# A change to a kernel

A Trainium2 kernel in raw Bass. Each change is traced through the code before it is run; then its result is given, and at the end why.

## The inputs

From the reference program:

~~~python
kernel_name = 'mk_lm_tower_d4_tok_ids512_r4_46eee4'
~~~

The reference program's inputs, by name, type and shape:

~~~text
x: int32 [2, 1024]
L0_tok_feature_table: float32 [121, 37]
L0_tok_special_embed: float32 [4, 128]
L0_tok_W1: float32 [37, 64]
L0_tok_b1: float32 [64]
L0_tok_W2: float32 [64, 128]
L0_tok_b2: float32 [128]
L0_attn_Wq: float32 [128, 128]
L0_attn_bq: float32 [128]
L0_attn_Wk: float32 [128, 128]
L0_attn_bk: float32 [128]
L0_attn_Wv: float32 [128, 128]
L0_attn_bv: float32 [128]
L0_ffn_fc1_w: float32 [512, 128]
L0_ffn_fc1_b: float32 [512]
L0_ffn_fc2_w: float32 [64, 512]
L0_ffn_fc2_b: float32 [64]
L1_attn_w_attn: float32 [128, 1544]
L1_attn_w_proj: float32 [512, 128]
L1_ffn_ln_g: float32 [128]
L1_ffn_ln_b: float32 [128]
L1_ffn_w_r: float32 [8, 128]
L1_ffn_b_r: float32 [8]
L1_ffn_W1: float32 [8, 128, 512]
L1_ffn_b1: float32 [8, 512]
L1_ffn_W2: float32 [8, 512, 128]
L1_ffn_b2: float32 [8, 128]
L2_attn_w_qkv: float32 [384, 128]
L2_attn_w_proj: float32 [128, 128]
L2_attn_b_proj: float32 [128]
L2_ffn_pos_w: float32 [128, 1, 3]
L2_ffn_pos_b: float32 [128]
L2_ffn_qkv_w: float32 [384, 128]
L2_ffn_qkv_b: float32 [384]
L2_ffn_wo_w: float32 [128, 128]
L2_ffn_wo_b: float32 [128]
L3_attn_Lambda_re: float32 [64]
L3_attn_Lambda_im: float32 [64]
L3_attn_B: float32 [64, 128, 2]
L3_attn_C: float32 [128, 64, 2]
L3_attn_D: float32 [128]
L3_attn_log_step: float32 [64]
L3_ffn_gate_w: float32 [128, 16]
L3_ffn_gate_b: float32 [16]
L3_ffn_shared_w1: float32 [128, 192]
L3_ffn_shared_b1: float32 [192]
L3_ffn_shared_w2: float32 [96, 128]
L3_ffn_shared_b2: float32 [128]
L3_ffn_shared_act: float32 [5]
L3_ffn_expert_w1: float32 [16, 128, 192]
L3_ffn_expert_b1: float32 [16, 192]
L3_ffn_expert_w2: float32 [16, 96, 128]
L3_ffn_expert_b2: float32 [16, 128]
L3_ffn_expert_act: float32 [16, 5]
~~~

## The kernel

This version passes the check below. Parts that the changes do not touch are left out, as marked.

~~~python
from contextlib import ExitStack
import numpy as np
import concourse.bass as bass
from concourse import mybir
F32 = mybir.dt.float32
I32 = mybir.dt.int32
ACT = mybir.ActivationFunctionType
ALU = mybir.AluOpType
AX = mybir.AxisListType
P = 128
D = 128
B = 2
S = 1024
N = B * S
TILES = N // P
CH = S // P
BF16 = mybir.dt.bfloat16
VOC = 121
EPS = 1e-5
BANK = 512
BIG = 1.0e30
FROM = 1
def signals(nc, m, prefix):
    def sem(name):
        m.signals.append(nc.alloc_semaphore(prefix + name))
        return m.signals[-1]
    return sem
def recycle(nc, m, w):
    nc.clear_and_free_semaphores(m.signals)
    m.signals = []
    nc.all_engine_barrier()
class Core:
    pass
def row(ap1d):
    return ap1d.rearrange("(a d) -> a d", a=1)
def col(ap1d):
# ... lines 37 to 43 stand in the diff
    out["ident"] = np.eye(P, dtype=np.float32)
    half, pos = D // 2, np.linspace(0.0, 1.0, D, dtype=np.float32) * np.float32(D // 2 - 1)
    i0 = np.clip(np.floor(pos).astype(np.int32), 0, half - 2)
    w = pos - i0.astype(np.float32)
    up = np.zeros((D, half), np.float32)
# ... lines 49 to 54 left out
    div = np.float32(2.0 * np.pi) / np.power(np.float32(S), np.arange(0, RET_D, 2, dtype=np.float32) / np.float32(RET_D))
    ang = np.arange(S, dtype=np.float32)[:, None] * div[None, :].astype(np.float32)
    freq = (np.arange(P) % RET_D) // 2
    out["ropecos"] = np.cos(ang).T[freq].astype(np.float32)
# ... lines 59 to 68 stand in the diff
        small = ctx.enter_context(nc.sbuf_tensor(f"{name}_small", [P, 8, TILES], F32))
        ps = ctx.enter_context(nc.psum_tensor(f"{name}_ps", [P, 4, BANK], F32))
        sem = signals(nc, m, f"{name}_")
        chain, var_ready, rstd_ready, normed, turned = (sem(x) for x in ("chain", "var_ready", "rstd_ready", "normed", "turned"))
# ... lines 73 to 75 left out
        block = ctx.enter_context(nc.Block())
        @block.vector
        def _(dve):
# ... lines 79 to 93 left out
            for t in range(TILES):
                if t % HALF == 0:
                    dve.wait_ge(rstd_ready, t // HALF + 1)
                dve.tensor_scalar(dst[:, t, :], src[:, t, :], mean[:, t:t + 1], rstd[:, t:t + 1],
                                  ALU.subtract, ALU.mult).then_inc(normed, 1)
        @block.gpsimd
        def _(pool):
            for k, of in enumerate(halves):
                pool.wait_ge(var_ready, k + 1)
                pool.tensor_tensor(rstd[:, of], small[:, 4, of], m.neghalf[:, of], ALU.pow).then_inc(rstd_ready, 1)
# ... lines 104 to 106 left out
        def _(pe):
            for t in range(TILES):
                pe.wait_ge(normed, t + 1)
                ins = pe.transpose(ps[:, t // 4, (t % 4) * P:(t % 4 + 1) * P], dst[:, t, :], m.ident)
                if t % 4 == 3:
                    ins.then_inc(turned, 1)
        @block.scalar
        def _(act):
            for g in range(TILES // 4):
                act.wait_ge(turned, g + 1)
                out = dstT[:, g * BANK:(g + 1) * BANK]
                if gain is None:
                    act.activation(out, ps[:, g, :], ACT.Copy)
                else:
                    act.activation(out, ps[:, g, :], ACT.Identity, bias=shift, scale=gain)
def load_stage(nc, m, w):
    with ExitStack() as ctx:
        def raw(name, shape, dt=F32):
            return ctx.enter_context(nc.sbuf_tensor(f"raw_{name}", shape, dt))
        sem = signals(nc, m, "")
# ... lines 127 to 156 left out
        jobs = [(raw_qkv0[:, c, :], m.wqkv0[:, c, :]) for c in range(3)]
# ... lines 158 to 167 left out
        block = ctx.enter_context(nc.Block())
        @block.scalar
        def _(act):
            for i, (_, dst) in enumerate(jobs):
                act.wait_ge(turned, i + 1)
                r, c = dst.shape
                act.activation(dst, ps[0:r, i % 8, 0:c], ACT.Copy).then_inc(copied, 1)
# ... lines 175 to 184 left out
def stage_l0_tables(nc, m, w):
    with ExitStack() as ctx:
        def sb(name, shape, dt=F32):
            return ctx.enter_context(nc.sbuf_tensor(f"l0_{name}", shape, dt))
        sem = signals(nc, m, "l0_")
        featT, hid = sb("featT", [37, VOC]), sb("hid", [64, VOC])
        gelu, emb, emb_n = sb("gelu", [VOC, D]), sb("emb", [VOC, D]), sb("emb_n", [VOC, D])
# ... lines 192 to 207 left out
        pe_step, act_step, dve_step, pool_step, special = (sem(x) for x in ("pe", "act", "dve", "pool", "special"))
        v_ones = sem("v_ones")
        SC = float(D) ** -0.5
        block = ctx.enter_context(nc.Block())
# ... lines 212 to 263 left out
        def _(sp):
            sp.wait_ge(dve_step, 1)
            sp.dma_start(emb[0:1, :], w["L0_tok_special_embed"][0:1, :]).then_inc(special, 16)
            sp.dma_start(emb[107:110, :], w["L0_tok_special_embed"][1:4, :]).then_inc(special, 16)
# ... lines 268 to 285 left out
            def link(ins):
                steps[0] += 1
                ins.then_inc(dve_step, 1)
                dve.wait_ge(dve_step, steps[0])
# ... lines 290 to 329 left out
def stage_l0_ffn(nc, m, w):
    NP = N // 2
    with ExitStack() as ctx:
        def sb(name, shape, dt=F32):
            return ctx.enter_context(nc.sbuf_tensor(f"l0f_{name}", shape, dt))
        sem = signals(nc, m, "l0f_")
        sT, hid = sb("sT", [P, NP]), sb("hid", [P, 4, NP])
# ... lines 337 to 344 left out
        hid_ready, hid_done, out_ready, out_done, dup = (sem(x) for x in ("hid_ready", "hid_done", "out_ready", "out_done", "dup"))
        change_ready, change_done = sem("change_ready"), sem("change_done")
        block = ctx.enter_context(nc.Block())
# ... lines 348 to 409 left out
        def sb(name, shape, dt=F32):
            return ctx.enter_context(nc.sbuf_tensor(f"l1_{name}", shape, dt))
# ... lines 412 to 418 left out
        r.pick = sb("pick", [P, RET_H, P], BF16)
# ... lines 420 to 425 left out
        def sb(name, shape, dt=F32):
            return ctx.enter_context(nc.sbuf_tensor(f"l1g_{name}", shape, dt))
        sem = signals(nc, m, "l1g_")
        x, u, w1, lw = (sb(k, [P, TILES * RET_H]) for k in ("x", "u", "w1", "lw"))
        spread = sb("spread", [P, TILES, SPLIT])
        LT, rest = sb("LT", [SPLIT, N]), sb("rest", [SPLIT, N])
        rows = sb("rows", [P, RET_H])
# ... lines 433 to 436 left out
        gates_ready, dve_step, act_step, pe_step = sem("gates_ready"), sem("dve_step"), sem("act_step"), sem("pe_step")
        v_ready, v_done, v_ones = sem("v_ready"), sem("v_done"), sem("v_ones")
        swapped, split_step = sem("swapped"), sem("split_step")
        block = ctx.enter_context(nc.Block())
# ... lines 441 to 506 left out
            def link(ins):
                steps[0] += 1
                ins.then_inc(dve_step, 1)
                dve.wait_ge(dve_step, steps[0])
# ... lines 511 to 555 left out
def l1_heads(nc, m, r):
# ... lines 557 to 560 left out
    with ExitStack() as ctx:
        def sb(name, shape, dt=F32):
            return ctx.enter_context(nc.sbuf_tensor(f"l1h_{name}", shape, dt))
        sem = signals(nc, m, "l1h_")
# ... lines 565 to 585 left out
        block = ctx.enter_context(nc.Block())
# ... lines 587 to 692 left out
        def _(dve):
# ... lines 694 to 696 left out
            with dve.Fori(0, B) as b:
# ... lines 698 to 771 left out
                for g in range(CH // 2):
                    yjob = 4 * RET_H + g
                    dve.wait_ge(y_filled, FROM + b * YJOBS + yjob + 1)
                    hh = m.h[:, bass.ds(b * CH + 2 * g, 2), :]
# ... lines 776 to 831 left out
def router(nc, m, r, name, E, wrT, extra):
    G = E + extra
    with ExitStack() as ctx:
        def sb(x, shape, dt=F32):
            return ctx.enter_context(nc.sbuf_tensor(f"{name}_{x}", shape, dt))
        sem = signals(nc, m, f"{name}_")
        lg, left, pick, kept = (sb(x, [P, TILES, E]) for x in ("lg", "left", "pick", "kept"))
        mx = sb("mx", [P, 3, TILES])
        ps_l = ctx.enter_context(nc.psum_tensor(f"{name}_ps_l", [P, BANK], F32))
        logits, exps, dve_step = sem("logits"), sem("exps"), sem("dve_step")
        block = ctx.enter_context(nc.Block())
        @block.tensor
        def _(pe):
            pe.wait_ge(r.s_router, r.n_router)
            pe.matmul(ps_l[:, 0:TILES * E].rearrange("p (t e) -> p t e", e=E), m.one[0:1, :],
                      r.b_r[:, :].unsqueeze(1).broadcast_to([1, TILES, E]), start=True, stop=False)
            for t in range(TILES):
                ins = pe.matmul(ps_l[:, t * E:(t + 1) * E], r.hT[:, t * P:(t + 1) * P], wrT, start=False, stop=(t == TILES - 1))
            ins.then_inc(logits, 1)
        @block.scalar
        def _(act):
            act.wait_ge(dve_step, 7)
            act.activation(r.gates[:, :, 0:E], lg[:, :, :], ACT.Exp).then_inc(exps, 1)
        @block.vector
        def _(dve):
            steps = [0]
            def link(ins):
                steps[0] += 1
                ins.then_inc(dve_step, 1)
                dve.wait_ge(dve_step, steps[0])
            def wide(x):
                return x.unsqueeze(2).broadcast_to([P, TILES, E])
            def take(k):
# ... lines 865 to 868 left out
                link(dve.tensor_tensor(pick[:, :, :], pick[:, :, :], wide(mx[:, 2, :]), ALU.is_equal))
            order = m.order[:, 16 - E:16].unsqueeze(1).broadcast_to([P, TILES, E])
            dve.wait_ge(logits, 1)
            link(dve.tensor_copy(left[:, :, :].rearrange("p t e -> p (t e)"), ps_l[:, 0:TILES * E]))
# ... lines 873 to 880 stand in the diff
            link(dve.tensor_reduce(mx[:, 0, :], r.gates[:, :, 0:E], AX.X, ALU.add))
            link(dve.reciprocal(mx[:, 0, :], mx[:, 0, :]))
            link(dve.tensor_tensor(r.gates[:, :, 0:E], r.gates[:, :, 0:E], wide(mx[:, 0, :]), ALU.mult))
# ... lines 884 to 1003 stand in the diff
            return ctx.enter_context(nc.sbuf_tensor(f"l1f_{name}", shape, dt))
# ... lines 1005 to 1010 stand in the diff
        with nc.Block() as block:
            @block.sync
            def _(sp):
                sp.dma_start(r.b_r[:, :], row(w["L1_ffn_b_r"])).then_inc(r.s_router, 16)
                sp.dma_start(r.ln_g[:, :], col(w["L1_ffn_ln_g"]), allow_slow_non_contiguous=True).then_inc(r.s_router, 16)
                sp.dma_start(r.ln_b[:, :], col(w["L1_ffn_ln_b"]), allow_slow_non_contiguous=True).then_inc(r.s_router, 16)
                sp.wait_ge(r.s_router, 48)
# ... lines 1018 to 1023 stand in the diff
    GROUPS = TILES // 4
    with ExitStack() as ctx:
        def sb(name, shape, dt=F32):
            return ctx.enter_context(nc.sbuf_tensor(f"l2_{name}", shape, dt))
        sem = signals(nc, m, "l2_")
# ... lines 1029 to 1032 left out
            def _(sp):
                sp.dma_start(b_proj[:, :], row(w["L2_attn_b_proj"])).then_inc(bias_in, 16)
# ... lines 1035 to 1045 left out
        ps_t = ctx.enter_context(nc.psum_tensor("l2_ps_t", [P, BANK], F32))
        ps_y = ctx.enter_context(nc.psum_tensor("l2_ps_y", [P, 2, BANK], F32))
        qkv_ready, qkv_in, qk_ready, qk_used, av_ready, dve_step, exps, normed, av_done = (
            sem(x) for x in ("qkv_ready", "qkv_in", "qk_ready", "qk_used", "av_ready", "dve_step", "exps", "normed", "av_done"))
        o_ready, o_turned, oT_in, spread, y_in, regrouped, yT_in, out_ready, out_used = (
            sem(x) for x in ("o_ready", "o_turned", "oT_in", "spread", "y_in", "regrouped", "yT_in", "out_ready", "out_used"))
        block = ctx.enter_context(nc.Block())
# ... lines 1053 to 1202 left out
        def sb(name, shape, dt=F32):
            return ctx.enter_context(nc.sbuf_tensor(f"t_{name}", shape, dt))
# ... lines 1205 to 1214 left out
        def sb(name, shape, dt=F32):
            return ctx.enter_context(nc.sbuf_tensor(f"tp_{name}", shape, dt))
        sem = signals(nc, m, "tp_")
# ... lines 1218 to 1220 left out
        ps_b = ctx.enter_context(nc.psum_tensor("tp_ps_b", [P, BANK], F32))
        loaded, dve_step, pool_step, v_ready, v_done, b_ready = (
            sem(x) for x in ("loaded", "dve_step", "pool_step", "v_ready", "v_done", "b_ready"))
        block = ctx.enter_context(nc.Block())
        @block.sync
        def _(sp):
            sp.dma_start(posw[:, :], w["L2_ffn_pos_w"].rearrange("d a k -> d (a k)")).then_inc(loaded, 16)
            sp.dma_start(posb[:, :], col(w["L2_ffn_pos_b"]), allow_slow_non_contiguous=True).then_inc(loaded, 16)
            sp.dma_start(r.qkvb[:, :], row(w["L2_ffn_qkv_b"])).then_inc(loaded, 16)
            sp.dma_start(r.wo_b[:, :], row(w["L2_ffn_wo_b"])).then_inc(loaded, 16)
            sp.wait_ge(loaded, 64)
# ... lines 1232 to 1256 left out
        def _(act):
            for t in range(CH):
                act.wait_ge(v_ready, t + 1)
                act.activation(r.v[:, t, :, 0:TW], ps_v[:, t % 2, 0:D].rearrange("p (h d) -> p h d", h=TH), ACT.Copy).then_inc(v_done, 1)
# ... lines 1261 to 1263 left out
            def link(ins):
                steps[0] += 1
                ins.then_inc(dve_step, 1)
                dve.wait_ge(dve_step, steps[0])
# ... lines 1268 to 1277 left out
def topk_attend(nc, m, r):
    SC = float(D) ** -0.5
# ... lines 1280 to 1283 left out
        def sb(name, shape, dt=F32):
            return ctx.enter_context(nc.sbuf_tensor(f"ta_{name}", shape, dt))
        sem = signals(nc, m, "ta_")
# ... lines 1287 to 1297 left out
        ps_t = ctx.enter_context(nc.psum_tensor("ta_ps_t", [P, S], F32))
# ... lines 1299 to 1303 left out
        s_ready, s_free, first_out, left_ready, left_exp, kept, turned, exT_in = (
            sem(x) for x in ("s_ready", "s_free", "first_out", "left_ready", "left_exp", "kept", "turned", "exT_in"))
# ... lines 1306 to 1308 left out
        block = ctx.enter_context(nc.Block())
# ... lines 1310 to 1418 left out
            def turn(at, i):
                act.wait_ge(turned, at.item0 + (i + 1))
                act.activation(exT[:, i % 2, :, :].rearrange("p j q -> p (j q)"), ps_t[:, :], ACT.Copy).then_inc(exT_in, 1)
# ... lines 1422 to 1531 left out
    def sb(name, shape, dt=F32):
        return ctx.enter_context(nc.sbuf_tensor(f"l3_{name}", shape, dt))
    r = Core()
    r.w1, r.w2, r.v1, r.v2, r.dd = (sb(x, [P, P]) for x in ("w1", "w2", "v1", "v2", "dd"))
# ... lines 1536 to 1543 left out
        def sb(name, shape, dt=F32):
            return ctx.enter_context(nc.sbuf_tensor(f"l3p_{name}", shape, dt))
        small = sb("small", [P, 32])
        r.B, r.C, r.D = sb("B", [ST, D, 2]), sb("C", [P, ST, 2]), sb("D", [P, 1])
# ... lines 1548 to 1555 left out
        ps_b = ctx.enter_context(nc.psum_tensor("l3p_ps_b", [P, BANK], F32))
        ps_c = ctx.enter_context(nc.psum_tensor("l3p_ps_c", [P, BANK], F32))
        sem = signals(nc, m, "l3p_")
        dve_step, act_step, outs, turned, x_ready = (sem(k) for k in ("dve_step", "act_step", "outs", "turned", "x_ready"))
# ... lines 1560 to 1562 left out
        ROUND = 12582912.0
        PI_BELOW = 3.1415925
        block = ctx.enter_context(nc.Block())
# ... lines 1566 to 1616 left out
            def link(ins):
                steps[0] += 1
                ins.then_inc(dve_step, 1)
                dve.wait_ge(dve_step, steps[0])
# ... lines 1621 to 1662 left out
def ssm_run(nc, m, r):
    JOBS = N // BANK
    with ExitStack() as ctx:
        def sb(name, shape, dt=F32):
            return ctx.enter_context(nc.sbuf_tensor(f"l3r_{name}", shape, dt))
        sem = signals(nc, m, "l3r_")
# ... lines 1669 to 1673 left out
        bu_ready, bu_used, z_ready, y_ready, u_ready, v_ready, out_ready, out_used = (
            sem(k) for k in ("bu_ready", "bu_used", "z_ready", "y_ready", "u_ready", "v_ready", "out_ready", "out_used"))
        block = ctx.enter_context(nc.Block())
        @block.tensor
        def _(pe):
            def drive(j):
# ... lines 1680 to 1682 left out
                pe.matmul(ps_2[:, j % 2, :], r.w2[:, :], m.xnT[:, j * BANK:(j + 1) * BANK], start=True, stop=True).then_inc(bu_ready, 1)
# ... lines 1684 to 1698 left out
        def _(dve):
            def add(j):
                dve.wait_ge(out_ready, j + 1)
                hh = m.h[:, 4 * j:4 * j + 4, :]
                dve.tensor_tensor(hh, hh, ps_o[:, j % 2, :].rearrange("p (t d) -> p t d", t=4), ALU.add).then_inc(out_used, 1)
            for j in range(JOBS):
# ... lines 1705 to 1712 left out
                dve.tensor_tensor_scan(y[:, j, :], r.fade[:, 0:1].broadcast_to([P, BANK]), z[:, k, :], start, ALU.mult, ALU.add)\
                   .then_inc(y_ready, 1)
                dve.wait_ge(y_ready, j + 1)
# ... lines 1716 to 1722 left out
        def _(pool):
            for j in range(JOBS):
                k, c = j % 2, slice((j % 2) * BANK, (j % 2 + 1) * BANK)
                pool.wait_ge(y_ready, j + 1)
                if j >= 2:
                    pool.wait_ge(out_ready, j - 1)
                pool.tensor_tensor(v[:, k, :], y[:, j, :], r.sin[:, c], ALU.mult).then_inc(v_ready, 1)
L3_E, L3_I = 16, 96
def stage_l3_ffn(nc, m, w):
    G = L3_E + 1
    with ExitStack() as ctx:
# ... lines 1734 to 1740 stand in the diff
        r.clamp = sb("clamp", [P, G, 2])
        r.limit = sb("limit", [P, 2, 2, G])
        r.b2_dram, r.b2_shared = w["L3_ffn_expert_b2"], row(w["L3_ffn_shared_b2"])
        sem = signals(nc, m, "l3f_")
        r.s_router, r.n_router = sem("router"), 32
        r.s_par, r.n_par = sem("par"), 64
        with nc.Block() as block:
            @block.sync
            def _(sp):
                sp.dma_start(r.gate_w[:, :], w["L3_ffn_gate_w"]).then_inc(r.s_router, 16)
                sp.dma_start(r.b_r[:, :], row(w["L3_ffn_gate_b"])).then_inc(r.s_router, 16)
                sp.dma_start(r.raw_act[:, 0:L3_E, :], w["L3_ffn_expert_act"].rearrange("(o e) a -> o e a", o=1)
                             .broadcast_to([P, L3_E, 5])).then_inc(r.s_par, 16)
                sp.dma_start(r.raw_act[:, L3_E, :], row(w["L3_ffn_shared_act"]).broadcast_to([P, 5])).then_inc(r.s_par, 16)
                sp.dma_start(r.raw_b1[0:L3_E, :], w["L3_ffn_expert_b1"]).then_inc(r.s_par, 16)
                sp.dma_start(r.raw_b1[L3_E:G, :], row(w["L3_ffn_shared_b1"])).then_inc(r.s_par, 16)
# ... lines 1757 to 1760 left out
def l3_expert_scalars(nc, m, r):
    G = L3_E + 1
    with ExitStack() as ctx:
        size, ex = (ctx.enter_context(nc.sbuf_tensor(f"l3s_{x}", [P, G, 2], F32)) for x in ("size", "ex"))
        ps = ctx.enter_context(nc.psum_tensor("l3s_ps", [P, BANK], F32))
        sem = signals(nc, m, "l3s_")
        turned, dve_step, act_step = (sem(x) for x in ("turned", "dve_step", "act_step"))
        block = ctx.enter_context(nc.Block())
        @block.tensor
        def _(pe):
            pe.wait_ge(r.s_par, r.n_par)
            pairs = r.raw_b1[:, :].rearrange("e (i two) -> e i two", two=2)
            for k in range(2):
                ins = pe.transpose(ps[0:L3_I, k * G:(k + 1) * G], pairs[:, :, k], m.ident[0:G, 0:G])
            ins.then_inc(turned, 1)
        @block.scalar
        def _(act):
            act.wait_ge(dve_step, 1)
            act.activation(ex[:, :, :], size[:, :, :], ACT.Exp, scale=-1.0).then_inc(act_step, 1)
            act.wait_ge(dve_step, 2)
            act.activation(ex[:, :, :], ex[:, :, :], ACT.Ln).then_inc(act_step, 1)
        @block.vector
        def _(dve):
            steps = [0]
            def link(ins):
                steps[0] += 1
                ins.then_inc(dve_step, 1)
                dve.wait_ge(dve_step, steps[0])
# ... lines 1789 to 1803 left out
def l3_experts(nc, m, r, w):
    G, GROUPS = L3_E + 1, 4
    UNITS = 2 * GROUPS
    LOOPS = L3_E // 2
    with ExitStack() as ctx:
        def sb(name, shape, dt=F32):
            return ctx.enter_context(nc.sbuf_tensor(f"l3e_{name}", shape, dt))
        sem = signals(nc, m, "l3e_")
        w1, w2 = sb("w1", [P, 2, 2 * L3_I]), sb("w2", [L3_I, 2, D])
        gate, sig, up_, te = (sb(x, [L3_I, GROUPS, BANK]) for x in ("gate", "sig", "up", "te"))
        gT, b2 = sb("gT", [G, N]), sb("b2", [G, D])
        prime = sb("prime", [P, 1])
        ps_g = ctx.enter_context(nc.psum_tensor("l3e_ps_g", [P, 2, BANK], F32))
        ps_u = ctx.enter_context(nc.psum_tensor("l3e_ps_u", [P, 2, BANK], F32))
        ps_d = ctx.enter_context(nc.psum_tensor("l3e_ps_d", [P, 2, BANK], F32))
        w1_in, w2_in = [sem("w1_in0"), sem("w1_in1")], [sem("w2_in0"), sem("w2_in1")]
        g_ready, u_ready, g_out, u_out, clipped, sig_ready, t1_ready, te_ready, down_ready, down_free = (
            sem(k) for k in ("g_ready", "u_ready", "g_out", "u_out", "clipped", "sig_ready", "t1_ready", "te_ready",
                             "down_ready", "down_free"))
        b2_in, gates_turned, gates_in, bias_ready, bias_added = (
            sem(x) for x in ("b2_in", "gates_turned", "gates_in", "bias_ready", "bias_added"))
        gates_scaled = sem("gates_scaled")
        gates_banks = [ps_g[0:G, 0, :], ps_g[0:G, 1, :], ps_u[0:G, 0, :], ps_u[0:G, 1, :]]
        block = ctx.enter_context(nc.Block())
        @block.sync
        def _(sp):
            def load(k, w1_src, w2_src, units):
                sp.wait_ge(u_ready, FROM + units)
                sp.dma_start(w1[:, k, :], w1_src).then_inc(w1_in[k], 16)
                sp.wait_ge(down_ready, FROM + units)
                sp.dma_start(w2[:, k, :], w2_src).then_inc(w2_in[k], 16)
# ... lines 1835 to 1933 left out
        def _(dve):
# ... lines 1935 to 1941 left out
            def add(it, u):
                g, n, e = u % GROUPS, it * UNITS + u, it * 2 + u // GROUPS
                dve.wait_ge(down_free, n + 1)
                dve.wait_ge(down_ready, FROM + n + 1)
                for t in range(4):
                    hh = m.h[:, 4 * g + t, :]
                    ins = dve.scalar_tensor_tensor(hh, ps_d[:, u % 2, t * P:(t + 1) * P], r.gates[:, 4 * g + t, bass.ds(e, 1)], hh,
                                                   ALU.mult, ALU.add)
                ins.then_inc(down_free, 1)
            dve.wait_ge(gates_turned, 4)
            dve.tensor_tensor(r.gates[:, :, :], r.gates[:, :, :], r.raw_act[:, :, 1].unsqueeze(1).broadcast_to([P, TILES, G]),
                              ALU.mult).then_inc(gates_scaled, 1)
            for g in range(4):
                dve.wait_ge(bias_ready, g + 1)
                hh = m.h[:, 4 * g:4 * g + 4, :]
                dve.tensor_tensor(hh, hh, ps_d[:, g % 2, :].rearrange("p (t d) -> p t d", t=4), ALU.add).then_inc(bias_added, 1)
            dve.wait_ge(gates_scaled, 1)
            dve.wait_ge(bias_added, 4)
            dve.sem_inc(down_free, 2)
            for u in range(3):
                clip(0, u)
            with dve.Fori(0, LOOPS) as it:
                for u in range(UNITS):
                    clip(it, u + 3)
                    add(it, u)
# ... lines 1967 to 1972 stand in the diff
    m.consts = sb("consts", [P, sum(CONST_COLS.values())])
    at, part = 0, {}
    for name, width in CONST_COLS.items():
        part[name] = m.consts[:, at:at + width]
# ... lines 1977 to 1983 stand in the diff
    m.w1f, m.fc1_b, m.fc2_b = sb("w1f", [P, 512]), sb("fc1_b", [P, 4]), sb("fc2_b", [1, 64])
    m.wqkv2, m.wproj2, m.wqkv3, m.wo = sb("wqkv2", [P, 3, D]), sb("wproj2", [P, D]), sb("wqkv3", [P, 3, D]), sb("wo", [P, D])
    m.wrT = sb("wrT", [P, 8])
    m.w_attn, m.w_proj1 = sb("w_attn", [P, 3 * HD + RET_H]), sb("w_proj1", [P, 4, D])
# ... lines 1988 to 1991 left out
    def sb(name, shape, dt=F32):
        return ctx.enter_context(nc.sbuf_tensor(name, shape, dt))
# ... lines 1994 to 2001 left out
def tower(nc, w, out, l0=stage_l0, stages=(stage_l1_attn, stage_l1_ffn, recycle, stage_l2_attn, stage_l2_ffn, recycle,
                                           stage_l3_attn, stage_l3_ffn)):
    with ExitStack() as ctx:
        m = Core()
        m.signals = []
# ... lines 2007 to 2017 left out
                def _(pool):
                    pool.memset(m.neghalf[:, :], -0.5)
            load_stage(nc, m, w)
            l0(nc, m, w)
        for stage in stages:
            stage(nc, m, w)
        with nc.semaphore("stored") as stored, nc.Block() as block:
            @block.sync
            def _(sp):
                sp.dma_start(out.rearrange("b (t p) d -> p (b t) d", p=P), m.h[:, :, :]).then_inc(stored, 16)
                sp.wait_ge(stored, 16)
# ... lines 2029 to 2041 left out
~~~

## The check

Each version is built for the chip and then run in the instruction-level simulator with its race detector on. The run must end, and the outputs must be finite and agree with the reference within bounds. A version can fail by a data race, a semaphore race, a deadlock, NaN or inf, wrong values, a read of memory that it has not written, or a refusal by the build. The simulator fills memory that was never written with NaN and refuses most reads of bytes that still belong to an earlier tile. The race detector takes semaphore waits and drains, with what follows from them, as order. Queue order serves between TensorE's matmuls and transposes, except in the row-tile case below; on another engine it does not order a compute instruction's write after an earlier compute instruction's read, whatever the distance. It also counts as data races, when nothing orders them, two engines on one PSUM bank and 32-partition quadrant, reads included; two matmuls from different row tiles of one tiling mode into one bank and quadrant; and two Pool instructions in which different Q7 cores both read or both write the same 16 partitions, the cores being counted from each operand's start partition. A wait on an engine's compute instruction covers its earlier compute instructions. Most reads of SBUF or PSUM bytes last written under another tensor's name are refused, padding included.

## Change 1, to the kernel above

~~~diff
--- before.py
+++ after.py
@@ -37,7 +37,7 @@
     return ap1d.rearrange("(d a) -> d a", a=1)
 RET_H, RET_D = 8, 64
 CONST_COLS = {"ident": 128, "interp": 128, "pairmean": 128, "one": 128, "pid": 1, "quarter": 4, "order": 16,
-              "expand": 256, "ropecos": S, "ropesin": S}
+              "expand": 256, "before": 128, "firsts": 32, "ropecos": S, "ropesin": S}
 FIRST_CONSTS = sum(CONST_COLS.values()) - 2 * S
 def constants():
     out = {}
@@ -59,10 +59,13 @@
     out["ropesin"] = np.sin(ang).T[freq].astype(np.float32)
     tok = np.arange(2 * P).reshape(1, 2, P)
     out["expand"] = (np.arange(P).reshape(P, 1, 1) == tok // 2).astype(np.float32).reshape(P, 256)
+    out["before"] = np.triu(np.ones((P, P), np.float32), 1)
+    out["firsts"] = np.broadcast_to(np.arange(32, dtype=np.float32) * P, (P, 32))
     out["pid"] = np.arange(P, dtype=np.float32)[:, None]
     out["quarter"] = (np.arange(P)[:, None] // 32 == np.arange(4)[None, :]).astype(np.float32)
     out["order"] = np.broadcast_to(np.arange(16, 0, -1, dtype=np.float32), (P, 16))
     return np.ascontiguousarray(np.concatenate([out[k] for k in CONST_COLS], axis=1), dtype=np.float32)
+L1_BLOCKS = 23
 def layernorm(nc, m, name, src, dst, dstT, gain=None, shift=None):
     with ExitStack() as ctx:
         stats = ctx.enter_context(nc.sbuf_tensor(f"{name}_stats", [P, TILES, 6], F32))
@@ -873,8 +876,12 @@
             take(0)
             link(dve.tensor_tensor(lg[:, :, :], left[:, :, :], wide(mx[:, 0, :]), ALU.subtract))
             dve.tensor_copy(kept[:, :, :], pick[:, :, :])
+            if r.picks is not None:
+                dve.tensor_copy(r.picks[:, 0, :, :], pick[:, :, :])
             link(dve.scalar_tensor_tensor(left[:, :, :], pick[:, :, :], -BIG, left[:, :, :], ALU.mult, ALU.add))
             take(1)
+            if r.picks is not None:
+                dve.tensor_copy(r.picks[:, 1, :, :], pick[:, :, :])
             link(dve.tensor_tensor(kept[:, :, :], kept[:, :, :], pick[:, :, :], ALU.add))
             dve.wait_ge(exps, 1)
             link(dve.tensor_tensor(r.gates[:, :, 0:E], r.gates[:, :, 0:E], kept[:, :, :], ALU.mult))
@@ -884,120 +891,214 @@
             if extra:
                 dve.memset(r.gates[:, :, E:G], 1.0)
 def l1_experts(nc, m, r):
-    E, GROUPS = 8, 4
-    UNITS = 2 * GROUPS
-    LOOPS = E // 2
+    E, NB = 8, L1_BLOCKS
+    ALL = B * NB
+    STAGES = 3
     with ExitStack() as ctx:
         def sb(name, shape, dt=F32):
             return ctx.enter_context(nc.sbuf_tensor(f"l1e_{name}", shape, dt))
         sem = signals(nc, m, "l1e_")
-        w1, w2, b1 = sb("w1", [P, 2, 512]), sb("w2", [P, 2, 4, D]), sb("b1", [P, 2, 4])
+        w1 = sb("w1", [P, STAGES, 512])
+        w2_all, b1_all = sb("w2_all", [P, E, 4 * D]), sb("b1_all", [P, E, 4])
+        w2, b1 = sb("w2", [P, STAGES, 4 * D]), sb("b1", [P, STAGES, 4])
         gT, b2 = sb("gT", [E, N]), sb("b2", [E, D])
-        hid = sb("hid", [P, 2, 4, BANK])
+        x, xT = sb("x", [P, 4, D]), sb("xT", [P, 2, P])
+        pre, hid = sb("pre", [P, 2, 4, P]), sb("hid", [P, 2, 4, P])
+        y = sb("y", [P, 4, D])
+        back = sb("back", [P, B, CH, 2, D])
         prime = sb("prime", [P, 1])
-        ps_u = ctx.enter_context(nc.psum_tensor("l1e_ps_u", [P, 4, BANK], F32))
+        rows_dram = nc.dram_tensor("l1e_rows", (ALL * P, D), F32).ap()
+        outs_dram = nc.dram_tensor("l1e_outs", (ALL * P, D), F32).ap()
+        ps_x = ctx.enter_context(nc.psum_tensor("l1e_ps_x", [P, 2, BANK], F32))
+        ps_u = ctx.enter_context(nc.psum_tensor("l1e_ps_u", [P, 2, BANK], F32))
         ps_d = ctx.enter_context(nc.psum_tensor("l1e_ps_d", [P, 2, BANK], F32))
-        w1_in, w2_in = [sem("w1_in0"), sem("w1_in1")], [sem("w2_in0"), sem("w2_in1")]
-        up_ready, hid_ready, down_ready, down_free = sem("up_ready"), sem("hid_ready"), sem("down_ready"), sem("down_free")
-        b2_in, gates_turned, gates_in, bias_ready, bias_added = (
-            sem(x) for x in ("b2_in", "gates_turned", "gates_in", "bias_ready", "bias_added"))
-        xn_added = sem("xn_added")
+        ps_b = ctx.enter_context(nc.psum_tensor("l1e_ps_b", [P, 2, BANK], F32))
+        w1_in = [sem(f"w1_in{k}") for k in range(STAGES)]
+        x_in = [sem(f"x_in{k}") for k in range(4)]
+        scattered, stored = [sem(f"scattered{b}") for b in range(B)], [sem(f"stored{b}") for b in range(B)]
+        gathered = [[sem(f"gathered{b}_{g}") for g in range(4)] for b in range(B)]
+        w2_in, b2_in, w2_staged = sem("w2_in"), sem("b2_in"), sem("w2_staged")
+        x_turned, xT_ready, up_ready, pre_ready, hid_ready, down_ready, y_ready = (
+            sem(k) for k in ("x_turned", "xT_ready", "up_ready", "pre_ready", "hid_ready", "down_ready", "y_ready"))
+        gates_turned, gates_in, bias_ready, bias_added, xn_added = (
+            sem(k) for k in ("gates_turned", "gates_in", "bias_ready", "bias_added", "xn_added"))
+        h_step = sem("h_step")
         block = ctx.enter_context(nc.Block())
         @block.sync
         def _(sp):
-            def load(k, e, units):
-                sp.wait_ge(up_ready, FROM + units * 4)
-                sp.wait_ge(hid_ready, FROM + units * 4)
-                sp.dma_start(w1[:, k, :], r.W1_dram[bass.ds(e, 1), :, :].rearrange("e p f -> p (e f)")).then_inc(w1_in[k], 16)
-                sp.dma_start(b1[:, k, :], r.b1_dram[bass.ds(e, 1), :].rearrange("e (c p) -> p (e c)", p=P),
-                             allow_slow_non_contiguous=True).then_inc(w1_in[k], 16)
-                sp.wait_ge(down_ready, FROM + units)
-                sp.dma_start(w2[:, k, :, :], r.W2_dram[bass.ds(e, 1), :, :].rearrange("e (c p) d -> p (e c) d", p=P)).then_inc(w2_in[k], 16)
-            load(0, 0, 0)
+            def load(n):
+                e = sp.value_load(r.owner[0:1, n // NB, n % NB:n % NB + 1], min_val=0, max_val=E - 1)
+                if n >= STAGES:
+                    sp.wait_ge(up_ready, n - STAGES + 1)
+                sp.dma_start(w1[:, n % STAGES, :], r.W1_dram[bass.ds(e, 1), :, :].rearrange("e p f -> p (e f)")).then_inc(w1_in[n % STAGES], 16)
+            def rows(n):
+                if n % NB == 0:
+                    sp.wait_ge(scattered[n // NB], 16 * 2 * CH)
+                if n >= 4:
+                    sp.wait_ge(x_turned, n - 3)
+                sp.dma_start(x[:, n % 4, :], rows_dram[n * P:(n + 1) * P, :]).then_inc(x_in[n % 4], 16)
+            def store(n):
+                sp.wait_ge(y_ready, n + 1)
+                sp.dma_start(outs_dram[n * P:(n + 1) * P, :], y[:, n % 4, :]).then_inc(stored[n // NB], 16)
+            sp.dma_start(w2_all[:, :, :].rearrange("p e (c d) -> p e c d", c=4), r.W2_dram.rearrange("e (c p) d -> p e c d", p=P)).then_inc(w2_in, 16)
+            sp.dma_start(b1_all[:, :, :], r.b1_dram.rearrange("e (c p) -> p e c", p=P), allow_slow_non_contiguous=True).then_inc(w2_in, 16)
             sp.dma_start(b2[:, :], r.b2_dram).then_inc(b2_in, 16)
-            with sp.Fori(0, LOOPS - 1) as it:
-                load(1, it * 2 + 1, it * UNITS)
-                load(0, it * 2 + 2, it * UNITS + GROUPS)
-            load(1, E - 1, (LOOPS - 1) * UNITS)
+            load(0)
+            load(1)
+            for n in range(3):
+                rows(n)
+            for n in range(ALL):
+                if n + 2 < ALL:
+                    load(n + 2)
+                if n + 3 < ALL:
+                    rows(n + 3)
+                if n >= 1:
+                    store(n - 1)
+            store(ALL - 1)
+        @block.gpsimd
+        def _(pool):
+            def scatter(b, t, k):
+                pool.indirect_dma_start(rows_dram, bass.IndirectOffsetOnAxis(r.slot[:, k, b * CH + t:b * CH + t + 1], axis=0),
+                                        r.hn[:, b * CH + t, :], None).then_inc(scattered[b], 16)
+            def gather(b, t, k):
+                pool.indirect_dma_start(back[:, b, t, k, :], None, outs_dram,
+                                        bass.IndirectOffsetOnAxis(r.slot[:, k, b * CH + t:b * CH + t + 1], axis=0)).then_inc(gathered[b][t // 2], 16)
+            def stage(n):
+                e = pool.value_load(r.owner[0:1, n // NB, n % NB:n % NB + 1], min_val=0, max_val=E - 1)
+                if n >= STAGES:
+                    pool.wait_ge(down_ready, n - STAGES + 1)
+                pool.tensor_copy(b1[:, n % STAGES, :].unsqueeze(1), b1_all[:, bass.ds(e, 1), :])
+                pool.tensor_copy(w2[:, n % STAGES, :].unsqueeze(1), w2_all[:, bass.ds(e, 1), :]).then_inc(w2_staged, 1)
+            jobs = [(t, k) for t in range(CH) for k in range(2)]
+            for t, k in jobs:
+                scatter(0, t, k)
+            pool.wait_ge(w2_in, 32)
+            for n in range(NB):
+                stage(n)
+                if n >= 2 and n - 2 < len(jobs):
+                    scatter(1, *jobs[n - 2])
+            for n in range(NB, ALL):
+                stage(n)
+                if n == NB + 4:
+                    pool.wait_ge(stored[0], 16 * NB)
+                if n >= NB + 4 and n - NB - 4 < len(jobs):
+                    gather(0, *jobs[n - NB - 4])
+            pool.wait_ge(stored[1], 16 * NB)
+            for t, k in jobs:
+                gather(1, t, k)
         @block.tensor
         def _(pe):
-            def up(it, u):
-                k, g, n = (u // GROUPS) % 2, u % GROUPS, it * UNITS + u
-                if g == 0:
-                    pe.wait_ge(w1_in[k], (it + u // UNITS) * 32 + 32)
+            def turn(n):
+                pe.wait_ge(x_in[n % 4], 16 * (n // 4 + 1))
+                if n >= 2:
+                    pe.wait_ge(xT_ready, n - 1)
+                pe.transpose(ps_x[:, n % 2, 0:P], x[:, n % 4, :], m.ident).then_inc(x_turned, 1)
+            def up(n):
+                pe.wait_ge(w1_in[n % STAGES], 16 * (n // STAGES + 1))
+                pe.wait_ge(xT_ready, n + 1)
+                if n >= 2:
+                    pe.wait_ge(pre_ready, n - 1)
                 for c in range(4):
-                    if isinstance(n, int) and n == 0:
-                        pe.wait_ge(gates_in, c + 1)
-                    pe.wait_ge(hid_ready, FROM + (it * (UNITS * 4) + (4 * u + c - 3)) if u >= 1 else FROM)
-                    pe.matmul(ps_u[:, c, :], w1[:, k, c * P:(c + 1) * P], r.hT[:, g * BANK:(g + 1) * BANK], start=True,
-                              stop=True).then_inc(up_ready, 1)
-            def down(it, u):
-                k, g, n = u // GROUPS, u % GROUPS, it * UNITS + u
-                if g == 0:
-                    pe.wait_ge(w2_in[k], it * 16 + 16)
-                pe.wait_ge(hid_ready, FROM + (n * 4 + 4))
-                pe.wait_ge(down_free, n + 1)
-                for t in range(4):
-                    for c in range(4):
-                        ins = pe.matmul(ps_d[:, u % 2, t * P:(t + 1) * P], hid[:, u % 2, c, t * P:(t + 1) * P], w2[:, k, c, :],
-                                        start=(c == 0), stop=(c == 3))
+                    ins = pe.matmul(ps_u[:, n % 2, c * P:(c + 1) * P], w1[:, n % STAGES, c * P:(c + 1) * P], xT[:, n % 2, :],
+                                    start=True, stop=True)
+                ins.then_inc(up_ready, 1)
+            def down(n):
+                pe.wait_ge(w2_staged, n + 1)
+                pe.wait_ge(hid_ready, n + 1)
+                if n >= 2:
+                    pe.wait_ge(y_ready, n - 1)
+                for c in range(4):
+                    ins = pe.matmul(ps_d[:, n % 2, 0:D], hid[:, n % 2, c, :], w2[:, n % STAGES, c * D:(c + 1) * D],
+                                    start=(c == 0), stop=(c == 3))
                 ins.then_inc(down_ready, 1)
-            for signal in (up_ready, down_ready):
-                pe.sem_inc(signal, FROM)
+            banks = [ps_u[0:E, 0, :], ps_u[0:E, 1, :], ps_d[0:E, 0, :], ps_d[0:E, 1, :]]
             for t in range(TILES):
-                ins = pe.transpose(ps_u[0:E, t // 4, (t % 4) * P:(t % 4 + 1) * P], r.gates[:, t, :], m.ident)
+                ins = pe.transpose(banks[t // 4][:, (t % 4) * P:(t % 4 + 1) * P], r.gates[:, t, :], m.ident)
                 if t % 4 == 3:
                     ins.then_inc(gates_turned, 1)
-            up(0, 0)
             pe.wait_ge(b2_in, 16)
             for t in range(TILES):
                 g = t // 4
-                if g >= 2 and t % 4 == 0:
-                    pe.wait_ge(bias_added, g - 1)
-                ins = pe.matmul(ps_d[:, g % 2, (t % 4) * P:(t % 4 + 1) * P], gT[:, t * P:(t + 1) * P], b2[:, :], start=True, stop=True)
+                if t % 4 == 0:
+                    pe.wait_ge(gates_in, g + 1)
+                    if g >= 2:
+                        pe.wait_ge(bias_added, g - 1)
+                ins = pe.matmul(ps_b[:, g % 2, (t % 4) * P:(t % 4 + 1) * P], gT[:, t * P:(t + 1) * P], b2[:, :], start=True, stop=True)
                 if t % 4 == 3:
                     ins.then_inc(bias_ready, 1)
-            with pe.Fori(0, LOOPS - 1) as it:
-                for u in range(UNITS):
-                    up(it, u + 1)
-                    down(it, u)
-            for u in range(UNITS):
-                if u + 1 < UNITS:
-                    up(LOOPS - 1, u + 1)
-                down(LOOPS - 1, u)
+            turn(0)
+            turn(1)
+            up(0)
+            for n in range(ALL):
+                if n + 2 < ALL:
+                    turn(n + 2)
+                if n + 1 < ALL:
+                    up(n + 1)
+                down(n)
         @block.scalar
         def _(act):
+            def flip(n):
+                act.wait_ge(x_turned, n + 1)
+                if n >= 2:
+                    act.wait_ge(up_ready, n - 1)
+                act.activation(xT[:, n % 2, :], ps_x[:, n % 2, 0:P], ACT.Identity, bias=r.ln_b[:, 0:1], scale=r.ln_g[:, 0:1]).then_inc(xT_ready, 1)
+            def gelu(n):
+                act.wait_ge(pre_ready, n + 1)
+                if n >= 2:
+                    act.wait_ge(down_ready, n - 1)
+                act.activation(hid[:, n % 2, :, :], pre[:, n % 2, :, :], ACT.Gelu).then_inc(hid_ready, 1)
             act.activation(prime[:, :], m.pid, ACT.Gelu)
-            act.sem_inc(hid_ready, FROM)
+            banks = [ps_u[0:E, 0, :], ps_u[0:E, 1, :], ps_d[0:E, 0, :], ps_d[0:E, 1, :]]
             for g in range(4):
                 act.wait_ge(gates_turned, g + 1)
-                act.activation(gT[:, g * BANK:(g + 1) * BANK], ps_u[0:E, g, :], ACT.Copy).then_inc(gates_in, 1)
-            with act.Fori(0, LOOPS) as it:
-                for u in range(UNITS):
-                    act.wait_ge(down_ready, FROM + it * UNITS + max(u - 1, 0))
-                    for c in range(4):
-                        act.wait_ge(up_ready, FROM + (it * (UNITS * 4) + (4 * u + c + 1)))
-                        act.activation(hid[:, u % 2, c, :], ps_u[:, c, :], ACT.Gelu, bias=b1[:, u // 4, c:c + 1]).then_inc(hid_ready, 1)
+                act.activation(gT[:, g * BANK:(g + 1) * BANK], banks[g], ACT.Copy).then_inc(gates_in, 1)
+            flip(0)
+            flip(1)
+            for n in range(ALL):
+                gelu(n)
+                if n + 2 < ALL:
+                    flip(n + 2)
         @block.vector
         def _(dve):
+            def bias(n):
+                dve.wait_ge(up_ready, n + 1)
+                dve.wait_ge(w2_staged, n + 1)
+                if n >= 2:
+                    dve.wait_ge(hid_ready, n - 1)
+                dve.tensor_tensor(pre[:, n % 2, :, :], ps_u[:, n % 2, :].rearrange("p (c s) -> p c s", c=4),
+                                  b1[:, n % STAGES, :].unsqueeze(2).broadcast_to([P, 4, P]), ALU.add).then_inc(pre_ready, 1)
+            def keep(n):
+                dve.wait_ge(down_ready, n + 1)
+                if n >= 4:
+                    dve.wait_ge(stored[(n - 4) // NB], 16 * ((n - 4) % NB + 1))
+                dve.tensor_copy(y[:, n % 4, :], ps_d[:, n % 2, 0:D]).then_inc(y_ready, 1)
+            def combine(b, t):
+                hh = m.h[:, b * CH + t, :]
+                for k in range(2):
+                    dve.scalar_tensor_tensor(hh, back[:, b, t, k, :], r.share[:, k, b * CH + t:b * CH + t + 1], hh,
+                                             ALU.mult, ALU.add).then_inc(h_step, 1)
+                    dve.wait_ge(h_step, 2 * (b * CH + t) + k + 1)
             dve.tensor_tensor(m.h[:, :, :], m.h[:, :, :], m.xn[:, :, :], ALU.add).then_inc(xn_added, 1)
             dve.wait_ge(xn_added, 1)
             for g in range(4):
                 dve.wait_ge(bias_ready, g + 1)
                 hh = m.h[:, 4 * g:4 * g + 4, :]
-                dve.tensor_tensor(hh, hh, ps_d[:, g % 2, :].rearrange("p (t d) -> p t d", t=4), ALU.add).then_inc(bias_added, 1)
+                dve.tensor_tensor(hh, hh, ps_b[:, g % 2, :].rearrange("p (t d) -> p t d", t=4), ALU.add).then_inc(bias_added, 1)
             dve.wait_ge(bias_added, 4)
-            dve.sem_inc(down_free, 2)
-            with dve.Fori(0, LOOPS) as it:
-                for u in range(UNITS):
-                    k, g, n = u // GROUPS, u % GROUPS, it * UNITS + u
-                    dve.wait_ge(down_free, n + 1)
-                    dve.wait_ge(down_ready, FROM + (n + 1))
-                    for t in range(4):
-                        hh = m.h[:, 4 * g + t, :]
-                        ins = dve.scalar_tensor_tensor(hh, ps_d[:, u % 2, t * P:(t + 1) * P],
-                                                       r.gates[:, 4 * g + t, bass.ds(it * 2 + k, 1)], hh, ALU.mult, ALU.add)
-                    ins.then_inc(down_free, 1)
+            bias(0)
+            for n in range(ALL):
+                if n + 1 < ALL:
+                    bias(n + 1)
+                keep(n)
+                after = n - (ALL - 4)
+                if after >= 0:
+                    dve.wait_ge(gathered[0][after], 64)
+                    combine(0, 2 * after)
+                    combine(0, 2 * after + 1)
+            for t in range(CH):
+                if t % 2 == 0:
+                    dve.wait_ge(gathered[1][t // 2], 64)
+                combine(1, t)
 def stage_l1_ffn(nc, m, w):
     with ExitStack() as ctx:
         def sb(name, shape, dt=F32):
@@ -1005,6 +1106,8 @@
         r = Core()
         r.hn, r.hT = sb("hn", [P, TILES, D]), sb("hT", [P, N])
         r.gates = sb("gates", [P, TILES, 8])
+        r.picks, r.share = sb("picks", [P, 2, TILES, 8]), sb("share", [P, 2, TILES])
+        r.slot, r.owner = sb("slot", [P, 2, TILES], I32), sb("owner", [P, B, L1_BLOCKS], I32)
         r.b_r, r.ln_g, r.ln_b = sb("b_r", [1, 8]), sb("ln_g", [P, 1]), sb("ln_b", [P, 1])
         r.b2_dram, r.b1_dram, r.W1_dram, r.W2_dram = w["L1_ffn_b2"], w["L1_ffn_b1"], w["L1_ffn_W1"], w["L1_ffn_W2"]
         r.s_router, r.n_router = signals(nc, m, "l1f_")("router"), 48
@@ -1018,6 +1121,7 @@
         layernorm(nc, m, "ln_l1f", m.h, m.xn, None)
         layernorm(nc, m, "ln_l1g", m.xn, r.hn, r.hT, gain=r.ln_g[:, 0:1], shift=r.ln_b[:, 0:1])
         router(nc, m, r, "l1r", 8, m.wrT[:, :], 0)
+        slots(nc, m, r, "l1s", 8, L1_BLOCKS)
         l1_experts(nc, m, r)
 def stage_l2_attn(nc, m, w):
     H, HW, ROLL = 8, 16, 32
@@ -1734,7 +1838,7 @@
         def sb(name, shape, dt=F32):
             return ctx.enter_context(nc.sbuf_tensor(f"l3f_{name}", shape, dt))
         r = Core()
-        r.hT, r.gates = m.xnT, sb("gates", [P, TILES, G])
+        r.hT, r.gates, r.picks = m.xnT, sb("gates", [P, TILES, G]), None
         r.gate_w, r.b_r = sb("gate_w", [P, L3_E]), sb("b_r", [1, L3_E])
         r.raw_act, r.raw_b1 = sb("raw_act", [P, G, 5]), sb("raw_b1", [G, 2 * L3_I])
         r.bias = sb("bias", [L3_I, 2, G])
@@ -1967,6 +2071,72 @@
             clip(LOOPS, 3)
             for u in range(GROUPS):
                 add(LOOPS, u)
+def slots(nc, m, r, name, E, blocks):
+    with ExitStack() as ctx:
+        def sb(x, shape, dt=F32):
+            return ctx.enter_context(nc.sbuf_tensor(f"{name}_{x}", shape, dt))
+        sem = signals(nc, m, f"{name}_")
+        kept, where = sb("kept", [P, TILES, E]), sb("where", [P, 2, TILES, E])
+        tot, cum = sb("tot", [P, B, E, CH]), sb("cum", [P, B, E, CH])
+        again, again_e = sb("again", [P, B, E, CH]), sb("again_e", [P, B, E])
+        size, end, start = (sb(x, [P, B, E]) for x in ("size", "end", "start"))
+        below = sb("below", [P, B, blocks, E])
+        slot, owner = sb("slot", [P, 2, TILES]), sb("owner", [P, B, blocks])
+        ps_r = ctx.enter_context(nc.psum_tensor(f"{name}_ps_r", [P, BANK], F32))
+        ps_t = ctx.enter_context(nc.psum_tensor(f"{name}_ps_t", [P, BANK], F32))
+        ranked, dve_step, resets = sem("ranked"), sem("dve_step"), sem("resets")
+        block = ctx.enter_context(nc.Block())
+        ROUND = 12582912.0
+        @block.tensor
+        def _(pe):
+            pe.wait_ge(dve_step, 1)
+            pe.matmul(ps_t[:, 0:TILES * E], m.one, kept[:, :, :].rearrange("p t e -> p (t e)"), start=True, stop=True).then_inc(ranked, 1)
+            pe.matmul(ps_r[:, 0:TILES * E], m.before, kept[:, :, :].rearrange("p t e -> p (t e)"), start=True, stop=True).then_inc(ranked, 1)
+        @block.gpsimd
+        def _(pool):
+            pool.memset(again[:, :, :, :], 1.0).then_inc(resets, 1)
+            pool.memset(again_e[:, :, :], 1.0).then_inc(resets, 1)
+            pool.wait_ge(resets, 2)
+            pool.memset(again[:, :, :, 0:1], 0.0).then_inc(resets, 1)
+            pool.memset(again_e[:, :, 0:1], 0.0).then_inc(resets, 1)
+        @block.vector
+        def _(dve):
+            steps = [0]
+            def link(ins):
+                steps[0] += 1
+                ins.then_inc(dve_step, 1)
+                dve.wait_ge(dve_step, steps[0])
+            def flat(x):
+                return x.rearrange("p b e t -> p (b e t)") if len(x.shape) == 4 else x.rearrange("p b e -> p (b e)")
+            link(dve.tensor_tensor(kept[:, :, :], r.picks[:, 0, :, :], r.picks[:, 1, :, :], ALU.add))
+            for k in range(2):
+                ins = dve.tensor_tensor(where[:, k, :, :], r.picks[:, k, :, :], r.gates[:, :, 0:E], ALU.mult)
+            link(ins)
+            link(dve.tensor_reduce(r.share[:, :, :], where[:, :, :, :], AX.X, ALU.add))
+            dve.wait_ge(ranked, 1)
+            link(dve.tensor_copy(tot[:, :, :, :], ps_t[:, 0:TILES * E].rearrange("p (b t e) -> p b e t", b=B, e=E)))
+            dve.wait_ge(resets, 4)
+            link(dve.tensor_tensor_scan(flat(cum[:, :, :, :]), flat(again[:, :, :, :]), flat(tot[:, :, :, :]), 0.0, ALU.mult, ALU.add))
+            link(dve.tensor_scalar(size[:, :, :], cum[:, :, :, CH - 1], 1.0 / P, 63.5 / P, ALU.mult, ALU.add))
+            link(dve.tensor_scalar(size[:, :, :], size[:, :, :], ROUND, None, ALU.add))
+            link(dve.tensor_scalar(size[:, :, :], size[:, :, :], ROUND, float(P), ALU.subtract, ALU.mult))
+            link(dve.tensor_tensor_scan(flat(end[:, :, :]), flat(again_e[:, :, :]), flat(size[:, :, :]), 0.0, ALU.mult, ALU.add))
+            link(dve.tensor_tensor(start[:, :, :], end[:, :, :], size[:, :, :], ALU.subtract))
+            dve.tensor_tensor(below[:, :, :, :], end[:, :, :].unsqueeze(2).broadcast_to([P, B, blocks, E]),
+                              m.firsts[:, 0:blocks].unsqueeze(1).unsqueeze(3).broadcast_to([P, B, blocks, E]), ALU.is_le)
+            link(dve.tensor_scalar(start[:, 1:B, :], start[:, 1:B, :], float(blocks * P), None, ALU.add))
+            link(dve.tensor_tensor(cum[:, :, :, :], cum[:, :, :, :], tot[:, :, :, :], ALU.subtract))
+            link(dve.tensor_tensor(cum[:, :, :, :], cum[:, :, :, :], start[:, :, :].unsqueeze(3).broadcast_to([P, B, E, CH]), ALU.add))
+            dve.wait_ge(ranked, 2)
+            link(dve.tensor_tensor(kept[:, :, :].rearrange("p (b t) e -> p b t e", b=B), cum[:, :, :, :].rearrange("p b e t -> p b t e"),
+                                   ps_r[:, 0:TILES * E].rearrange("p (b t e) -> p b t e", b=B, e=E), ALU.add))
+            for k in range(2):
+                ins = dve.tensor_tensor(where[:, k, :, :], r.picks[:, k, :, :], kept[:, :, :], ALU.mult)
+            link(ins)
+            link(dve.tensor_reduce(slot[:, :, :], where[:, :, :, :], AX.X, ALU.add))
+            dve.tensor_copy(r.slot[:, :, :], slot[:, :, :])
+            link(dve.tensor_reduce(owner[:, :, :], below[:, :, :, :], AX.X, ALU.add))
+            dve.tensor_scalar(r.owner[:, :, :], owner[:, :, :], float(E - 1), None, ALU.min)
 def tower_memory(nc, m, ctx):
     def sb(name, shape, dt=F32):
         return ctx.enter_context(nc.sbuf_tensor(name, shape, dt))
@@ -1977,7 +2147,7 @@
         at += width
     m.ident, m.interp, m.pairmean, m.one = (part[x] for x in ("ident", "interp", "pairmean", "one"))
     m.ropecos, m.ropesin, m.expand, m.pid = (part[x] for x in ("ropecos", "ropesin", "expand", "pid"))
-    m.quarter, m.order = part["quarter"], part["order"]
+    m.quarter, m.order, m.before, m.firsts = part["quarter"], part["order"], part["before"], part["firsts"]
     m.h, m.xn, m.xnT = sb("h", [P, TILES, D]), sb("xn", [P, TILES, D]), sb("xnT", [P, N])
     m.neghalf = sb("neghalf", [P, TILES])
     m.wqkv0, m.fc1T, m.fc2T = sb("wqkv0", [P, 3, D]), sb("fc1T", [P, 4, D]), sb("fc2T", [P, 4, 64])
~~~

### Trace

**Step 1. Hunks in order.**
- Constants: `before` (128 columns) and `firsts` (32) join `CONST_COLS`, plus `L1_BLOCKS = 23`.
- `router`: two copies of `pick` into `r.picks`.
- `l1_experts`: rewritten as 46 blocks of 128 slots. It adds DRAM `rows_dram` and `outs_dram`, scatter and gather DMAs, two PSUM pairs and new semaphores.
- `stage_l1_ffn`: allocates `picks`, `share`, `slot`, `owner`, and calls `slots`.
- `stage_l3_ffn`: `r.picks = None`.
- `slots`: new function. `tower_memory`: names `before` and `firsts`.

**Step 2. Constants.** `part` is cut by walking `CONST_COLS`, and `constants()` concatenates in the same order, so both names have bytes. `before` is `triu(...,1)`, so the matmul `lhsT.T @ rhs` gives row m the sum over k < m, an exclusive rank. `firsts` holds 0, 128, 256 and so on. These agree.

**Step 3. Router copies.** Is `pick` overwritten by `take(1)` before the copy to `picks[:, 0]` has read it? The next `link(dve.scalar_tensor_tensor(left...))` waits on a later DVE instruction, and that wait covers the copy. The second copy is followed by a linked add. No fault there.

**Step 4. `slots` arithmetic.** For count 0, `size` is 63.5/128 = 0.496, rounded to 0. For 1 it is 0.504, giving 1; for 128 it is 1.496, giving 1. Adding and subtracting 12582912 rounds at spacing 1, so this is a ceiling. The scan over t resets through `again[..., 0:1] = 0`, and `end` resets per b through `again_e`. Batch 1 gets 23·128 = 2944 added to `start`. Is 23 enough? 2048 picks plus at most 8·127 = 1016 padding makes 3064, and floor(3064/128) is 23. `owner` counts ends at or below the block's first slot and is capped at 7. The arithmetic is right.

**Step 5. `slots` ordering.** Pool's partial memsets wait for `resets` 2, and DVE waits for 4. PE waits for `dve_step` 1. `kept` is rewritten only after `ranked` 2, so after both matmuls. `below` is unlinked, but the linked adds after it cover it before its reduce. Access patterns such as `[P, B, 23, E]` have three free dimensions. `ps_t` and `ps_r` are separate tensors of one bank each. The last writes of `r.slot` and `r.owner` leave the block unlinked; the following block starts after the old one ends. No fault appears.

**Step 6. PSUM and PE order in `l1_experts`.** Four pairs of banks make 8 banks, exactly the 16 KiB. The gate transposes use `ps_u` and `ps_d`; `up(0)` follows the bias matmuls, which waited for `gates_in` 4. `ps_x` slot n%2 is rewritten after `xT_ready` n-1, `ps_u` after `pre_ready` n-1, and `ps_d` after `y_ready` n-1. For n=2 each awaits the first use of slot 0. The banks hold.

**Step 7. Can the engines lock?** PE order is turn(n+2), up(n+1), down(n); DVE order is bias(n+1), keep(n). up(2) needs `pre_ready` 1, from bias(0). down(0) needs `hid_ready` 1. SP at n=1 needs `up_ready` 1 and `x_turned` 1, then reaches store(0). At n=20, rows(23) needs 256 on `scattered[1]`; Pool issues those at stages 2 to 17. At stage 27 Pool waits for `stored[0]` 368, whose last store needs keep(22), which needs no stage beyond 23. No cycle.

**Step 8. Weights.** `w1` slot n%3 is reloaded after `up_ready` n-2, by which the previous load of that slot was consumed, so each `w1_in` has one DMA in flight. Pool's `w2`/`b1` copies wait for `down_ready` n-2, and bias(n-3) came before that. Both read tables waited for with `w2_in` 32. Closed.

**Step 9. Who writes `rows_dram`?** It is a fresh `nc.dram_tensor` of 46·128 = 5888 rows. Its only writer is `scatter`: per b, 8·2 DMAs of 128 rows, 2048 rows, 4096 in all. No memset or zeroing DMA of `rows_dram` exists in the changed code. The reader is
`sp.dma_start(x[:, n % 4, :], rows_dram[n * P:(n + 1) * P, :])`, for every n from 0 to 45, whole blocks. So 5888 - 4096 = 1792 rows are read that nothing wrote, whatever the routing. The first likely holes are in the last block of expert 0: with about 256 picks that is block 1 or 2, and block 22 is padding wherever fewer than 23 blocks are used.

**Step 10. Does anything stop those rows?** After `x_in`, `pe.transpose` and the `xT` activation consume the whole `[128, 128]` block. The garbage is one token's column in `xT`, one row of `y`, and a row of `outs_dram` that `gather` never names, so with a token-wise transpose the final output might stay finite. But the check counts the read itself as a failure, and fills those bytes with NaN. No line closes this one.

**Step 11. `stored`.** `keep(n)` for n ≥ 4 waits `stored[(n-4)//NB] >= 16*((n-4)%NB+1)`. At n=4 the value is 16, while stores 0 to 3 may all be issued, since SP only waits `y_ready` between them. The Trainium skill's DMA page states that completion is not FIFO per issuing engine, and that DMAs in flight sharing one semaphore let a later one's increments fill an earlier one's count. So by that wait alone, increments of stores 1 to 3 could fill the count meant for store 0; whether `keep(4)`'s earlier wait on `down_ready`, which comes after PE's wait for rows(6), already orders it after store 0 is left open here. A second fault, a semaphore race, is possible here. The later totals, 16·23, are sound.

**Step 12. The other DMA counts.** `x_in[n % 4]` has one DMA in flight per slot, closed by `x_turned` n-3. `scattered[b]` and `gathered[b][g]` are waited only at totals (256 and 64). In `combine`, each add to `m.h` waits on `h_step`. Scatter targets of different picks are distinct rows by step 4, and batch 1 lies past row 2944.

**Step 13. Weighing.** One fault stands, and a second is possible. The unwritten padding rows are read on every schedule, and come at about block 1 or 2, before DVE reaches keep(4). The shared `stored` semaphore is met later and is a close second, should DRAM padding be tolerated or a race over it be reported first. A SBUF total cannot be formed from the printed lines; `back` and `w2_all` add 16 KiB each. The forecast is a refusal over reading DRAM rows never written, with a semaphore race as the main alternative.

Verdict before the run: it reads memory that it has not written, or goes out of bounds (chance of passing: 8 in 100).

### Result

The version produced NaN or inf.

~~~text
NonfiniteError: l1e_rows has 14592 nan elements, 89.0625%
~~~

## Trying a fix

Step 9: 14592 NaN elements at 89.0625% make a 16384-element `l1e_rows` block read, 114 of 128 rows being never-scattered padding. The rows need zeroing before `scatter`. The `stored` semaphores that step 11 doubted become one per `y` slot too.

~~~diff
--- before.py
+++ after.py
@@ -916,5 +916,6 @@
         w1_in = [sem(f"w1_in{k}") for k in range(STAGES)]
         x_in = [sem(f"x_in{k}") for k in range(4)]
-        scattered, stored = [sem(f"scattered{b}") for b in range(B)], [sem(f"stored{b}") for b in range(B)]
+        scattered, stored = [sem(f"scattered{b}") for b in range(B)], [sem(f"stored{k}") for k in range(4)]
+        blank, zeroed = sem("blank"), sem("zeroed")
         gathered = [[sem(f"gathered{b}_{g}") for g in range(4)] for b in range(B)]
         w2_in, b2_in, w2_staged = sem("w2_in"), sem("b2_in"), sem("w2_staged")
@@ -940,5 +941,8 @@
             def store(n):
                 sp.wait_ge(y_ready, n + 1)
-                sp.dma_start(outs_dram[n * P:(n + 1) * P, :], y[:, n % 4, :]).then_inc(stored[n // NB], 16)
+                sp.dma_start(outs_dram[n * P:(n + 1) * P, :], y[:, n % 4, :]).then_inc(stored[n % 4], 16)
+            sp.wait_ge(blank, 1)
+            for n in range(ALL):
+                sp.dma_start(rows_dram[n * P:(n + 1) * P, :], x[:, 0, :]).then_inc(zeroed, 16)
             sp.dma_start(w2_all[:, :, :].rearrange("p e (c d) -> p e c d", c=4), r.W2_dram.rearrange("e (c p) d -> p e c d", p=P)).then_inc(w2_in, 16)
             sp.dma_start(b1_all[:, :, :], r.b1_dram.rearrange("e (c p) -> p e c", p=P), allow_slow_non_contiguous=True).then_inc(w2_in, 16)
@@ -971,4 +975,6 @@
                 pool.tensor_copy(w2[:, n % STAGES, :].unsqueeze(1), w2_all[:, bass.ds(e, 1), :]).then_inc(w2_staged, 1)
             jobs = [(t, k) for t in range(CH) for k in range(2)]
+            pool.memset(x[:, 0, :], 0.0).then_inc(blank, 1)
+            pool.wait_ge(zeroed, 16 * ALL)
             for t, k in jobs:
                 scatter(0, t, k)
@@ -981,8 +987,10 @@
                 stage(n)
                 if n == NB + 4:
-                    pool.wait_ge(stored[0], 16 * NB)
+                    for k in range(4):
+                        pool.wait_ge(stored[k], 16 * ((NB - k + 3) // 4))
                 if n >= NB + 4 and n - NB - 4 < len(jobs):
                     gather(0, *jobs[n - NB - 4])
-            pool.wait_ge(stored[1], 16 * NB)
+            for k in range(4):
+                pool.wait_ge(stored[k], 16 * ((ALL - k + 3) // 4))
             for t, k in jobs:
                 gather(1, t, k)
@@ -1071,5 +1079,5 @@
                 dve.wait_ge(down_ready, n + 1)
                 if n >= 4:
-                    dve.wait_ge(stored[(n - 4) // NB], 16 * ((n - 4) % NB + 1))
+                    dve.wait_ge(stored[n % 4], 16 * (n // 4))
                 dve.tensor_copy(y[:, n % 4, :], ps_d[:, n % 2, 0:D]).then_inc(y_ready, 1)
             def combine(b, t):
~~~

All 5888 rows are zeroed from `x[:, 0, :]` before the first scatter, and `rows(0)` overwrites that slot only after those DMAs. Each `stored` semaphore now has one store in flight, and Pool's counts are 6, 6, 6, 5 and then 12, 12, 11, 11. Four semaphores are added and no SBUF. The remaining risk is a hidden fault, such as the indirect DMAs being tracked over the whole DRAM tensor; passing is more likely than not. Chance of passing: 72 in 100.

The patched version passed the check.

The run confirms that clearing `rows_dram` before `scatter` removes the report; the patched version was not run on a chip. The clear cures that fault. Given up is some overlap: Pool waits for all 46 clears although batch 0 needs 23, and SP issues them before its weight loads. A separate semaphore for batch 1's clears would narrow the wait.

## Why change 1 failed

The rule comes from the check: DRAM that was never written holds NaN, and a DMA that reads it counts as a failure whether or not the values are used later. Before the change there was no such buffer: `up` took its columns straight from `r.hT`, which `layernorm` had filled whole.

On a chip the unwritten rows would hold whatever was there. `gather` takes only rows named by `r.slot`, and the up and down matmuls keep tokens apart. Whether stale NaN bits would spread in the transpose through `m.ident` was not run, so harm on a chip is unclear.

The trace in hindsight. Step 9 decided it, and its counts hold. Step 13 has the report's form wrong, "a refusal over reading DRAM rows never written": the version ended in a `NonfiniteError`. Its "block 1 or 2" was a guess; the message names no block. Step 10's doubt about how far NaN travels stays open, as the run stopped on `l1e_rows` itself.

Step 11's shared `stored` wait was not reported by the failing run, and the patched version replaces it. Its "SP only waits `y_ready` between them" is not exact, since `load` and `rows` also wait there, on `up_ready` and `x_turned`. By the order in the code it is no race: `keep(4)` waits for `down_ready` 5, PE issued down(4) after turn(6) had waited for rows(6), and SP had issued rows(6) after stores 0 and 1, on the same queue.

To carry over. When a change scatters rows into a padded buffer and reads it back in whole blocks, count the rows written against the rows read. Any shortfall must be written before it is read, or left out of the read. A clear that also covers scattered rows must be waited for before the scatter that writes them.
